# A change to a kernel

A Trainium2 kernel in raw Bass. Each change is traced through the code before it is run; then its result is given, and at the end why.

## The inputs

The reference program's inputs, by name, type and shape:

~~~text
L0_attn_x: float32 [4, 2048, 256]
L0_attn_rkv_w: float32 [1536, 256]
L0_attn_out_w: float32 [256, 512]
L0_attn_time_decay: float32 [256]
L0_attn_time_first: float32 [256]
L0_attn_time_decay_rev: float32 [256]
L0_attn_time_first_rev: float32 [256]
L0_ffn_gate_w: float32 [32, 256]
L0_ffn_gate_b: float32 [32]
L0_ffn_w1: float32 [32, 257, 1024]
L0_ffn_w2: float32 [32, 1025, 256]
L1_attn_wq: float32 [256, 256]
L1_attn_wk: float32 [256, 256]
L1_attn_wv: float32 [256, 256]
L1_ffn_router_prob: float32 [4, 512, 4]
L1_ffn_norm_w: float32 [256]
L1_ffn_norm_b: float32 [256]
L1_ffn_q_w: float32 [256, 256]
L1_ffn_q_b: float32 [256]
L1_ffn_k_w: float32 [256, 256]
L1_ffn_k_b: float32 [256]
L1_ffn_v_w: float32 [256, 256]
L1_ffn_v_b: float32 [256]
L1_ffn_o_w: float32 [256, 256]
L1_ffn_o_b: float32 [256]
~~~

## The kernel

This version passes the check below. Parts that the changes do not touch are left out, as marked.

~~~python
from contextlib import ExitStack
import concourse.bass as bass
from concourse import mybir
F32 = mybir.dt.float32
F32R = mybir.dt.float32r
ALU = mybir.AluOpType
ACT = mybir.ActivationFunctionType
AX_X = mybir.AxisListType.X
P = 128
B, T, D = 4, 2048, 256
TOK = B * T
GT = 512
J = GT // P
NG = TOK // GT
CC = D // P
EPS = 1e-5
def wait(eng, sem, value, step=None):
    if isinstance(value, int):
        if value > 0:
            eng.wait_ge(sem, value)
        return
    eng.wait_ge(sem, value)
    if step is not None:
        eng.sem_inc(step, 1)
# ... lines 25 to 37 left out
    def __init__(self, eng, sem, per_round, step=None):
        self.eng, self.sem, self.per, self.step = eng, sem, per_round, step
# ... lines 40 to 48 left out
    def link(self, ins, apart=False):
# ... lines 50 to 60 left out
    def sb(self, name, shape, dt=F32):
        return self.ctx.enter_context(self.nc.sbuf_tensor(f"{self.tag}_{name}", shape, dt))
    def ps(self, name, shape, dt=F32):
        return self.ctx.enter_context(self.nc.psum_tensor(f"{self.tag}_{name}", shape, dt))
    def sem(self, name):
        self.sems.append(self.nc.alloc_semaphore(name=f"{self.tag}_{name}"))
        return self.sems[-1]
def group(v, g):
    if isinstance(g, int):
        return v[g]
    n = len(v.shape)
    axes = " ".join("abcdef"[:n - 1])
    return v[bass.ds(g, 1)].rearrange(f"o {axes} -> (o a) {' '.join('abcdef'[1:n - 1])}")
def tokens(ap):
    return ap.rearrange("(g j p) n -> g p j n", j=J, p=P)
def held(ap):
    return ap.rearrange("(g p j) n -> g p j n", j=J, p=P)
# ... lines 78 to 80 left out
        ins = nc.vector.bn_stats(stats[:, j, :], src[:, j, :])
    ch.link(ins, apart=True)
    for j in range(J):
        ins = nc.vector.bn_aggr(mv[:, j, :], stats[:, j, :])
# ... lines 85 to 90 left out
        ins = nc.vector.tensor_scalar(dst[:, j, :], src[:, j, :], mv[:, j, 0:1], rstd[:, j:j + 1],
                                      ALU.subtract, ALU.mult)
    return ins
def phase_norm_x(nc, x_v, ident_d, xnT_d):
    NX = 4
    with ExitStack() as ctx:
        m = Mem(nc, ctx, "nx")
        X = [m.sb(f"X{u}", [P, J, D]) for u in range(NX)]
        XN, XT = ([m.sb(f"XN{u}", [P, J, D]) for u in range(2)], [m.sb(f"XT{u}", [P, CC, GT]) for u in range(3)])
# ... lines 100 to 104 left out
        ident = m.sb("ident", [P, P])
        PT = [m.ps(f"PT{u}", [P, CC, GT]) for u in range(2)]
        x_ld = [m.sem(f"x_ld{u}") for u in range(NX)]
        t_st = [m.sem(f"t_st{u}") for u in range(3)]
        const_ld, half_set, stat, var, eps, rs, xn_done, turned, xt = (m.sem(n) for n in (
# ... lines 110 to 196 left out
def phase_attention(nc, tag, H, DH, scale, qk_d, v_d, out_d, ident_d, units=None):
    N = len(units) if units else B * H
    NBLK = T // P
    W = 512
    NCH = T // W
    NQ = 3 * DH
# ... lines 203 to 269 left out
    with ExitStack() as ctx:
# ... lines 271 to 280 left out
        ident = m.sb("ident", [P, P])
        if TWO:
            O = [m.sb(f"O{u}", [P, NBLK, DH]) for u in range(2)]
            REC = [m.sb(f"REC{u}", [P, W // P, NCH]) for u in range(2)]
            FO = [m.sb(f"FO{u}", [P, W]) for u in range(2)]
        else:
# ... lines 287 to 289 left out
            O = [m.sb(f"O{u}", [P, W]) for u in range(2)]
# ... lines 291 to 307 left out
        def set_ones(eng, u):
            for h in HALVES:
                lo = (h + NQ) // 32 * 32
# ... lines 311 to 419 left out
        def _(pool):
# ... lines 421 to 440 left out
            def add(it, i, kb):
# ... lines 442 to 680 left out
def phase_wkv(nc, xnT_d, wT_d, decay_d, first_d, ident_d, ycat_d):
# ... lines 682 to 685 left out
    with ExitStack() as ctx:
# ... lines 687 to 690 left out
        XT = [m.sb(f"XT{u}", [P, CC, T]) for u in range(2)]
# ... lines 692 to 695 left out
        ident = m.sb("ident", [P, P])
# ... lines 697 to 703 left out
        stored, x_ld = ([m.sem(f"{q}{u}") for u in range(2)] for q in ("stored", "x_ld"))
# ... lines 705 to 743 left out
        def _(pe):
            pe.wait_ge(const_ld, 64)
            def project(b, n):
# ... lines 747 to 750 left out
                for q, free in enumerate((dd, v_got, r_got)):
                    row = (dr * 3 + ROW[q]) * D + h * P
                    wait(pe, free, g)
                    for tt in range(TC // 512):
                        t0 = span(dr, c) + tt * 512
# ... lines 756 to 779 left out
        def _(act):
# ... lines 781 to 784 left out
            def weights(b, n):
# ... lines 786 to 789 left out
                nc.scalar.activation(timed(V[s][:, :], dr), PQ[1][:, :], ACT.Copy).then_inc(v_got, 1)
# ... lines 791 to 798 left out
                nc.scalar.activation(E1[s][:, :], DL[s][:, :], ACT.Relu, bias=pc[:, j:j + 1]).then_inc(relu, 1)
# ... lines 800 to 821 left out
        def _(pool):
            for g in range(B * NU):
# ... lines 824 to 828 left out
                nc.gpsimd.tensor_tensor(EV[s][:, :], E2S[s][:, :], V[s][:, :], ALU.mult).then_inc(pv, 1)
                wait(pool, n_put, g - 1)
                wait(pool, ex, 4 * g + 3)
                nc.gpsimd.tensor_tensor(T2[s][:, :], E2[s][:, :], V[s][:, :], ALU.mult).then_inc(pv, 1)
        @block.vector
        def _(dve):
            dve.wait_ge(const_ld, 64)
            dve.wait_ge(w_exp, 1)
            nc.vector.tensor_scalar(w[:, :], w[:, :], -1.0, None, ALU.mult).then_inc(w_ready, 1)
# ... lines 838 to 840 left out
            nc.vector.tensor_tensor(pc[:, :], w[:, :], u_[:, :], ALU.add).then_inc(w_ready, 1)
# ... lines 842 to 867 left out
            def sums(b, n):
# ... lines 869 to 871 left out
                nc.vector.tensor_tensor_scan(NUM[s][:, 1:TC + 1], E1S[s][:, :], EV[s][:, :], NUM[s][:, 0:1],
                                             ALU.mult, ALU.add).then_inc(num_done, 1)
                wait(dve, ex, 4 * g + 4)
                nc.vector.tensor_tensor_scan(DEN[s][:, 1:TC + 1], E1S[s][:, :], E2S[s][:, :], DEN[s][:, 0:1],
                                             ALU.mult, ALU.add).then_inc(den_done, 1)
                wait(dve, n_put, g - 1)
                wait(dve, num_done, g + 1)
                nc.vector.tensor_tensor(T1[s][:, :], E1[s][:, :], NUM[s][:, 0:TC], ALU.mult).then_inc(t1_done, 1)
# ... lines 880 to 882 left out
                nc.vector.tensor_tensor(PD[s][:, :], E1[s][:, :], DEN[s][:, 0:TC], ALU.mult).then_inc(t3_done, 1)
# ... lines 884 to 887 left out
            def denominator(b, n):
                s, g = n % 2, NU * b + n
                wait(dve, t3_done, g + 1)
                nc.vector.tensor_tensor(PD[s][:, :], PD[s][:, :], E2[s][:, :], ALU.add).then_inc(d_done, 1)
                wait(dve, er_min, g + 1)
                wait(dve, d_done, g + 1)
                nc.vector.scalar_tensor_tensor(out=PD[s][:, :], in0=ER[s][:, :], scalar=1.0, in1=PD[s][:, :],
                                               op0=ALU.add, op1=ALU.mult).then_inc(p_done, 1)
            def result(b, n):
# ... lines 897 to 901 left out
                nc.vector.tensor_tensor(timed(Y[s][:, :], dr), NP[:, :], G[s][:, :], ALU.mult).then_inc(y_done, 1)
# ... lines 903 to 916 left out
            denominator(*last)
            result(*last)
EXPERTS = 32
HEADS1, DH1 = 16, 16
HEADS2, DH2 = 8, 32
# ... lines 922 to 934 stand in the diff
        ST0, ST1 = (m.sb(q, [P, J, 6]) for q in ("ST0", "ST1"))
        MV0, MV1 = (m.sb(q, [P, J, 2]) for q in ("MV0", "MV1"))
        VE0, VE1, RS0, RS1, nhalf = (m.sb(q, [P, J]) for q in ("VE0", "VE1", "RS0", "RS1", "nhalf"))
        ident = m.sb("ident", [P, P])
        GW = m.sb("GW", [P, CC, EXPERTS])
        GB = m.sb("GB", [B * EXPERTS, 1])
        PA = [m.ps(f"PA{u}", [P, J, D]) for u in range(2)]
        PT = m.ps("PT", [P, CC, GT])
        PG = m.ps("PG", [B * EXPERTS, GT])
        const_ld, ow_ld, half_set, o_stat, o_var, o_cent, a_done, stat0, stat1, var0, var1, eps0, eps1, rs0, rs1 = (
            m.sem(n) for n in ("const_ld", "ow_ld", "half_set", "o_stat", "o_var", "o_cent", "a_done", "stat0",
                               "stat1", "var0", "var1", "eps0", "eps1", "rs0", "rs1"))
        x_sum, xn_done, half_turned, turned, xt, gated, logits = (m.sem(n) for n in (
            "x_sum", "xn_done", "half_turned", "turned", "xt", "gated", "logits"))
# ... lines 949 to 970 stand in the diff
            for dst, ap in ((ident[:, :], ident_d), (GW[:, :, :], gw_d.rearrange("(c p) n -> p c n", p=P))):
                sp.dma_start(dst, ap).then_inc(const_ld, 16)
            for b in range(B):
                sp.dma_start(GB[b * EXPERTS:(b + 1) * EXPERTS, :], gb_d).then_inc(const_ld, 16)
# ... lines 975 to 981 left out
            for u in range(NX):
                sp.wait_ge(x_st[u], 16 * len(range(u, NGR, NX)))
        @block.gpsimd
        def _(pool):
            nc.gpsimd.memset(nhalf[:, :], -0.5).then_inc(half_set, 1)
            pool.wait_ge(half_set, 1)
            def scale0(g):
                wait(pool, var0, g + 1)
                nc.gpsimd.tensor_scalar(VE0[:, :], MV0[:, :, 1], EPS, None, ALU.add).then_inc(eps0, 1)
                wait(pool, eps0, g + 1)
                nc.gpsimd.tensor_tensor(RS0[:, :], VE0[:, :], nhalf[:, :], ALU.pow).then_inc(rs0, 1)
            def scale1(g):
                wait(pool, var1, g + 1)
                nc.gpsimd.tensor_scalar(VE1[:, :], MV1[:, :, 1], EPS, None, ALU.add).then_inc(eps1, 1)
                wait(pool, eps1, g + 1)
                nc.gpsimd.tensor_tensor(RS1[:, :], VE1[:, :], nhalf[:, :], ALU.pow).then_inc(rs1, 1)
# ... lines 998 to 1003 left out
        def _(pe):
            def source(g):
                u = g % 2
                wait(pe, a_ld[u], 16 * (g // 2 + 1))
                wait(pe, x_sum, g - 1)
                for j in range(J):
                    for q in range(NC):
                        ins = nc.tensor.matmul(PA[u][:, j, :], A[u][:, q, j * P:(j + 1) * P], OC[:, q, :],
                                               start=(q == 0), stop=(q == NC - 1))
                ins.then_inc(a_done, 1)
            def turn(g):
                wait(pe, xn_done, g + 1)
                for c in range(CC):
# ... lines 1017 to 1044 stand in the diff
                for c in range(CC):
                    if c < CC - 1:
# ... lines 1047 to 1065 stand in the diff
                wait(dve, a_done, g + 1)
                for j in range(J):
                    ins = nc.vector.bn_stats(ST0[:, j, :], PA[g % 2][:, j, :])
                ins.then_inc(stat0, 1)
                wait(dve, stat0, g + 1)
                for j in range(J):
                    ins = nc.vector.bn_aggr(MV0[:, j, :], ST0[:, j, :])
                ins.then_inc(var0, 1)
            def add(g):
                u = g % NX
                wait(dve, rs0, g + 1)
                wait(dve, x_ld[u], 16 * (g // NX + 1))
                for j in range(J):
                    ins = nc.vector.scalar_tensor_tensor(out=X[u][:, j, :], in0=PA[g % 2][:, j, :],
                                                         scalar=RS0[:, j:j + 1], in1=X[u][:, j, :],
                                                         op0=ALU.mult, op1=ALU.add)
                ins.then_inc(x_sum, 1)
            def stats_x(g):
                wait(dve, x_sum, g + 1)
                for j in range(J):
                    ins = nc.vector.bn_stats(ST1[:, j, :], X[g % NX][:, j, :])
                ins.then_inc(stat1, 1)
                wait(dve, stat1, g + 1)
                for j in range(J):
                    ins = nc.vector.bn_aggr(MV1[:, j, :], ST1[:, j, :])
                ins.then_inc(var1, 1)
# ... lines 1092 to 1098 stand in the diff
            for q in range(NC):
                ins = nc.vector.bn_stats(OST[:, q, :], OW[:, q, :])
            ins.then_inc(o_stat, 1)
            dve.wait_ge(o_stat, 1)
            for q in range(NC):
                ins = nc.vector.bn_aggr(OMV[:, q, :], OST[:, q, :])
            ins.then_inc(o_var, 1)
            dve.wait_ge(o_var, 1)
            for q in range(NC):
                ins = nc.vector.tensor_scalar(OC[:, q, :], OW[:, q, :], OMV[:, q, 0:1], None, ALU.subtract)
            ins.then_inc(o_cent, 1)
            stats_a(0)
            for g in range(NGR):
                add(g)
                stats_x(g)
                normed(g)
                if g + 1 < NGR:
                    stats_a(g + 1)
def phase_sliced(nc, ao_d, x_d, xnew_d, scales, ident_d, w_d, bias_d, nw_d, nb_d, qk_d, v_d):
    E4 = T // GT
    NGR = B * E4
    H, DH = HEADS2, DH2
    NX = 3
    tag = "r6"
    with ExitStack() as ctx:
        m = Mem(nc, ctx, tag)
        A = [m.sb(f"A{u}", [P, J, D]) for u in range(NX)]
        X = [m.sb(f"X{u}", [P, J, D]) for u in range(NX)]
        XS, XI = ([m.sb(f"{q}{u}", [P, J, D]) for u in range(2)] for q in ("XS", "XI"))
        XT = [m.sb(f"XT{u}", [P, CC, GT]) for u in range(2)]
        ST0, ST1 = (m.sb(q, [P, J, 6]) for q in ("ST0", "ST1"))
        MV0, MV1 = (m.sb(q, [P, J, 2]) for q in ("MV0", "MV1"))
        VE0, RS0 = (m.sb(q, [P, J]) for q in ("VE0", "RS0"))
# ... lines 1132 to 1134 left out
        ident = m.sb("ident", [P, P])
# ... lines 1136 to 1140 left out
        BCE = m.sb("BCE", [P, E4, 2 * CC])
# ... lines 1142 to 1145 left out
        PT = m.ps("PT", [P, CC, GT])
        PO = [m.ps(f"PO{a}", [P, CC, GT]) for a in range(2)]
        PV = m.ps("PV", [P, J, D])
        const_ld, half_set, stat0, stat1, var0, var1, eps0, eps1, rs0, rs1 = (m.sem(n) for n in (
            "const_ld", "half_set", "stat0", "stat1", "var0", "var1", "eps0", "eps1", "rs0", "rs1"))
        nb0_done, x_sum, xs_done, xi_done, turned, xt, proj, vproj = (m.sem(n) for n in (
# ... lines 1152 to 1154 left out
        a_ld, x_ld = ([m.sem(f"{n}{u}") for u in range(NX)] for n in ("a_ld", "x_ld"))
        xs_st, l_st = ([m.sem(f"{n}{u}") for u in range(2)] for n in ("xs_st", "l_st"))
        block = ctx.enter_context(nc.Block())
        def rows(e):
# ... lines 1159 to 1164 left out
        def _(sp):
            def load(g):
                b, e = divmod(g, E4)
                u = g % NX
                wait(sp, x_sum, g - NX + 1)
                sp.dma_start(A[u][:, :, :], ao_d[b][:, e * J:(e + 1) * J, :]).then_inc(a_ld[u], 16)
                wait(sp, xi_done, g - NX + 1)
                wait(sp, xs_done, g - NX + 1)
                sp.dma_start(X[u][:, :, :], group(held(x_d), g)).then_inc(x_ld[u], 16)
            def store(g):
                u = g % 2
                wait(sp, xs_done, g + 1)
                sp.dma_start(group(held(xnew_d), g), XS[u][:, :, :]).then_inc(xs_st[u], 16)
# ... lines 1178 to 1193 left out
            sp.dma_start(ident[:, :], ident_d).then_inc(const_ld, 16)
# ... lines 1195 to 1211 left out
        def _(pool):
            nc.gpsimd.memset(nhalf[:, :, :], -0.5).then_inc(half_set, 1)
            pool.wait_ge(half_set, 1)
            def scale0(g):
                wait(pool, var0, g + 1)
                nc.gpsimd.tensor_scalar(VE0[:, :], MV0[:, :, 1], EPS, None, ALU.add).then_inc(eps0, 1)
                wait(pool, eps0, g + 1)
                nc.gpsimd.tensor_tensor(RS0[:, :], VE0[:, :], nhalf[:, 0, :], ALU.pow).then_inc(rs0, 1)
            def scale1(g):
                wait(pool, var1, g + 1)
                nc.gpsimd.tensor_scalar(VE1[:, 0, :], MV1[:, :, 1], 1.0 + EPS, EPS * EPS, ALU.mult,
                                        ALU.add).then_inc(eps1, 1)
                nc.gpsimd.tensor_scalar(VE1[:, 1, :], MV1[:, :, 1], EPS, None, ALU.add).then_inc(eps1, 1)
                wait(pool, eps1, 2 * g + 2)
                nc.gpsimd.tensor_tensor(scales[:, g, :, :], VE1[:, :, :], nhalf[:, :, :], ALU.pow).then_inc(rs1, 1)
# ... lines 1227 to 1232 left out
        def _(pe):
# ... lines 1234 to 1246 left out
            def turn(g):
                wait(pe, xi_done, g + 1)
                wait(pe, xt, g)
# ... lines 1250 to 1253 left out
                ins.then_inc(turned, 1)
            def project(g):
                e, u = g % E4, g % 2
                ks = rows(e)
                wait(pe, xt, g + 1)
# ... lines 1259 to 1261 left out
                for a in range(2):
                    wait(pe, lo_done, so_far(g - 1, CC * a + (CC if a else len(rows((g - 1) % E4))) - 1))
                    for h in range(CC if a else len(ks)):
                        for c, k in enumerate(ks):
                            lo = a * D + h * P
# ... lines 1267 to 1279 left out
        def _(act):
            def shifted(g):
                u = g % 2
                wait(act, x_sum, g + 1)
                wait(act, nb0_done, g + 1)
                wait(act, xs_st[u], 16 * (g // 2))
                for j in range(J):
                    ins = nc.scalar.activation(XS[u][:, j, :], X[g % NX][:, j, :], ACT.Identity,
                                               bias=NB0[u][:, j:j + 1])
                ins.then_inc(xs_done, 1)
            def copy_turned(g):
                wait(act, turned, g + 1)
                wait(act, vproj, g - 1)
                nc.scalar.activation(XT[g % 2][:, :, :], PT[:, :, :], ACT.Copy).then_inc(xt, 1)
            def high(g):
                e, u = g % E4, g % 2
                wait(act, l_st[u], 80 * (g // 2))
                for a in range(2):
                    wait(act, proj, 2 * g + a + 1)
                    for c in range(CC if a else len(rows(e))):
                        q = a * CC + c
                        nc.scalar.activation(HI[u][:, q, :], PO[a][:, c, :], ACT.Identity,
                                             bias=BCE[:, e, q:q + 1]).then_inc(hi_done, 1)
# ... lines 1303 to 1308 left out
        def _(dve):
            def stats_a(g):
                wait(dve, a_ld[g % NX], 16 * (g // NX + 1))
                for j in range(J):
                    ins = nc.vector.bn_stats(ST0[:, j, :], A[g % NX][:, j, :])
                ins.then_inc(stat0, 1)
                wait(dve, stat0, g + 1)
                for j in range(J):
                    ins = nc.vector.bn_aggr(MV0[:, j, :], ST0[:, j, :])
                ins.then_inc(var0, 1)
            def add(g):
                u = g % NX
                wait(dve, rs0, g + 1)
                wait(dve, x_ld[u], 16 * (g // NX + 1))
# ... lines 1323 to 1325 left out
                ins.then_inc(x_sum, 1)
                wait(dve, xs_done, g - 1)
                nc.vector.scalar_tensor_tensor(out=NB0[g % 2][:, :], in0=MV0[:, :, 0], scalar=-1.0, in1=RS0[:, :],
                                               op0=ALU.mult, op1=ALU.mult).then_inc(nb0_done, 1)
            def stats_x(g):
                wait(dve, x_sum, g + 1)
                for j in range(J):
                    ins = nc.vector.bn_stats(ST1[:, j, :], X[g % NX][:, j, :])
                ins.then_inc(stat1, 1)
                wait(dve, stat1, g + 1)
                for j in range(J):
                    ins = nc.vector.bn_aggr(MV1[:, j, :], ST1[:, j, :])
                ins.then_inc(var1, 1)
            def inner(g):
                u = g % 2
                wait(dve, rs1, g + 1)
                wait(dve, turned, g - 1)
# ... lines 1343 to 1355 left out
            def values(g):
# ... lines 1357 to 1359 left out
                nc.vector.tensor_tensor(VB[u][:, :, :, :], PV[:, :, :].rearrange("p j (h d) -> p h j d", d=DH),
                                        bv, ALU.add).then_inc(v_done, 1)
            stats_a(0)
# ... lines 1363 to 1365 left out
            for c in range(CC):
                nc.vector.tensor_scalar(WS[:, c, :], WQ[:, c, :], NW[:, c:c + 1], None, ALU.mult).then_inc(w_scaled, 1)
            for g in range(NGR):
                add(g)
                stats_x(g)
                if g + 1 < NGR:
                    stats_a(g + 1)
                inner(g)
                if g == 0:
                    dve.wait_ge(b_put, 1)
                    nc.vector.tensor_tensor(BCE[:, :, :],
                                            PO[0][:, 0, 0:E4 * 2 * CC].rearrange("p (e q) -> p e q", q=2 * CC),
                                            BC[:, :].unsqueeze(1).to_broadcast([P, E4, 2 * CC]),
                                            ALU.add).then_inc(b_done, 1)
                    nc.vector.tensor_tensor(BVE[:, :, :], PV[:, :, :],
                                            BV[:, :].unsqueeze(1).to_broadcast([P, E4, D]), ALU.add).then_inc(b_done, 1)
# ... lines 1382 to 1386 left out
            values(NGR - 1)
def phase_rope(nc, routed_d, eo_d, x_d, xnew_d, ident_d, w_d, rope_d, qk_d, v_d):
    E4 = T // GT
    NGR = B * E4
    H, DH = HEADS1, DH1
# ... lines 1392 to 1408 stand in the diff
        ident = m.sb("ident", [P, P])
        MEAN = m.sb("MEAN", [P, P])
        WQ, WC = (m.sb(q, [P, CC, 3 * D]) for q in ("WQ", "WC"))
        ROPE = m.sb("ROPE", [P, NBK, 2, 2, DH // 2])
        COS, SIN = (m.sb(q, [P, NBK, DH // 2, 2]) for q in ("COS", "SIN"))
        TS = [m.sb(f"TS{u}", [P, 2 * D]) for u in range(2)]
        QR = [m.sb(f"QR{u}", [P, J, 2 * D]) for u in range(2)]
        QF = [m.sb(f"QF{u}", [P, GT]) for u in range(2)]
        HI = [m.sb(f"HI{u}", [P, 4, GT], F32R) for u in range(2)]
        LO = [m.sb(f"LO{u}", [P, 4, GT], F32R) for u in range(2)]
        VB = [m.sb(f"VB{u}", [P, H, J, VW]) for u in range(2)]
        PA = m.ps("PA", [P, J, D])
        PT = m.ps("PT", [P, CC, GT])
        QK = [m.ps(f"QK{u}", [P, 2 * D]) for u in range(2)]
        PV = m.ps("PV", [P, 2, D])
        PQ = m.ps("PQ", [P, GT])
# ... lines 1425 to 1432 stand in the diff
        a_ld, x_ld, x_st = ([m.sem(f"{n}{u}") for u in range(NX)] for n in ("a_ld", "x_ld", "x_st"))
        l_st = [m.sem(f"l_st{u}") for u in range(2)]
        block = ctx.enter_context(nc.Block())
        @block.sync
        def _(sp):
# ... lines 1438 to 1445 stand in the diff
                sp.dma_start(X[u][:, :, :], group(held(x_d), g)).then_inc(x_ld[u], 16)
            def store(g):
                wait(sp, x_sum, g + 1)
                sp.dma_start(group(held(xnew_d), g), X[g % NX][:, :, :]).then_inc(x_st[g % NX], 16)
            def store_qkv(g):
                b, e = divmod(g, E4)
# ... lines 1452 to 1454 left out
                sp.dma_start(out[:, :, e * J:(e + 1) * J, :], VB[u][:, :, :, :]).then_inc(l_st[u], 16)
                qk = qk_d.rearrange("a l (b h) d t -> b a l (h d) t", b=B)[b]
                for a in range(2):
                    wait(sp, split_done, 4 * g + 2 * a + 2)
                    for part, tile in enumerate((HI, LO)):
# ... lines 1460 to 1466 stand in the diff
            sp.dma_start(ROPE[:, :, :, :, :], rope_d).then_inc(const_ld, 16)
            load(1)
            for g in range(NGR):
                if g + 2 < NGR:
                    load(g + 2)
# ... lines 1472 to 1476 left out
            for u in range(NX):
                sp.wait_ge(x_st[u], 16 * len(range(u, NGR, NX)))
# ... lines 1479 to 1481 left out
        def _(pool):
# ... lines 1483 to 1486 left out
            ins.then_inc(vb_set, 1)
            pool.wait_ge(vb_set, 1)
            for u in range(2):
                ins = nc.gpsimd.memset(VB[u][:, :, :, DH:DH + 1], 1.0)
# ... lines 1491 to 1498 stand in the diff
                wait(pool, var1, g + 1)
                nc.gpsimd.tensor_scalar(VE1[:, :], MV1[:, :, 1], EPS, None, ALU.add).then_inc(eps1, 1)
                wait(pool, roped, J * (g - 1))
                wait(pool, v_done, 2 * (g - 1))
                wait(pool, eps1, g + 1)
                nc.gpsimd.tensor_tensor(RS1[g % 2][:, :], VE1[:, :], nhalf[:, :], ALU.pow).then_inc(rs1, 1)
# ... lines 1505 to 1525 left out
                    split(g - 1, 3)
            for k in range(4):
                split(NGR - 1, k)
        @block.tensor
# ... lines 1530 to 1541 stand in the diff
                    wait(pe, xt, CC * (g - 1) + c + 1)
                    for j in range(J):
                        ins = nc.tensor.transpose(PT[:, c, j * P:(j + 1) * P],
                                                  X[g % NX][:, j, c * P:(c + 1) * P], ident[:, :])
                    if c < CC - 1:
                        ins.then_inc(half_turned, 1)
                ins.then_inc(turned, 1)
            def project(g, j):
                u = g % 2
                wait(pe, xt, CC * (g + 1))
                wait(pe, roped, J * g + j - 1)
                for c in range(CC):
                    ins = nc.tensor.matmul(QK[j % 2][:, :], XT[u][:, c, j * P:(j + 1) * P], WC[:, c, 0:2 * D],
                                           start=(c == 0), stop=(c == CC - 1))
                ins.then_inc(proj, 1)
            def project_v(g, q):
                u = g % 2
                wait(pe, v_done, 2 * g + q)
                for jj in range(2):
                    j = 2 * q + jj
                    for c in range(CC):
                        ins = nc.tensor.matmul(PV[:, jj, :], XT[u][:, c, j * P:(j + 1) * P], WC[:, c, 2 * D:3 * D],
                                               start=(c == 0), stop=(c == CC - 1))
                ins.then_inc(vproj, 1)
            def turn_qk(g, k):
# ... lines 1567 to 1570 left out
                for j in range(J):
                    ins = nc.tensor.transpose(PQ[:, j * P:(j + 1) * P], QR[u][:, j, k * P:(k + 1) * P], ident[:, :])
# ... lines 1573 to 1601 left out
        def _(act):
            def copy_turned(g):
                for c in range(CC):
                    if c < CC - 1:
                        wait(act, half_turned, g + 1)
                    else:
                        wait(act, turned, g + 1)
                    wait(act, vproj, 2 * (g - 1))
                    nc.scalar.activation(XT[g % 2][:, c, :], PT[:, c, :], ACT.Copy).then_inc(xt, 1)
            def take_qk(g, k):
                wait(act, qk_put, 4 * g + k + 1)
                wait(act, split_done, 4 * g + k - 1)
                nc.scalar.activation(QF[k % 2][:, :], PQ[:, :], ACT.Copy).then_inc(qk_got, 1)
            def values(g, q):
                u = g % 2
                wait(act, vproj, 2 * g + q + 1)
                wait(act, rs1, g + 1)
                wait(act, l_st[u], 80 * (g // 2))
                for jj in range(2):
                    j = 2 * q + jj
# ... lines 1622 to 1630 stand in the diff
                values(g, 0)
                if g > 0:
                    take_qk(g - 1, 2)
                    take_qk(g - 1, 3)
                values(g, 1)
            for k in range(4):
# ... lines 1637 to 1651 stand in the diff
                wait(dve, x_ld[u], 16 * (g // NX + 1))
                for j in range(J):
                    ins = nc.vector.scalar_tensor_tensor(out=X[u][:, j, :], in0=PA[:, j, :], scalar=RS0[:, j:j + 1],
                                                         in1=X[u][:, j, :], op0=ALU.mult, op1=ALU.add)
                ins.then_inc(x_sum, 1)
            def stats_x(g):
                wait(dve, x_sum, g + 1)
                for j in range(J):
                    ins = nc.vector.bn_stats(ST1[:, j, :], X[g % NX][:, j, :])
                ins.then_inc(stat1, 1)
                wait(dve, stat1, g + 1)
                for j in range(J):
                    ins = nc.vector.bn_aggr(MV1[:, j, :], ST1[:, j, :])
                ins.then_inc(var1, 1)
            def rope(g, j):
                u, blk, n = g % 2, J * (g % E4) + j, J * g + j
# ... lines 1668 to 1671 left out
                wait(dve, rs1, g + 1)
                nc.vector.scalar_tensor_tensor(out=ts, in0=qk[:, :, :, ::-1], scalar=RS1[u][:, j:j + 1], in1=sin,
                                               op0=ALU.mult, op1=ALU.mult).then_inc(crossed, 1)
                wait(dve, crossed, n + 1)
                nc.vector.scalar_tensor_tensor(out=qk, in0=qk, scalar=RS1[u][:, j:j + 1], in1=cos,
                                               op0=ALU.mult, op1=ALU.mult).then_inc(direct, 1)
                if j == 0:
# ... lines 1679 to 1685 stand in the diff
            dve.wait_ge(o_stat, 1)
            for b in range(B):
                ins = nc.vector.bn_aggr(OMV[:, b, :], OST[:, b, :])
            ins.then_inc(o_var, 1)
            dve.wait_ge(o_var, 1)
# ... lines 1691 to 1697 stand in the diff
            for c in range(CC):
                nc.vector.tensor_tensor(WC[:, c, 0:2 * D], WQ[:, c, 0:2 * D], QK[0][:, :],
                                        ALU.subtract).then_inc(w_cent, 1)
                nc.vector.tensor_tensor(WC[:, c, 2 * D:3 * D], WQ[:, c, 2 * D:3 * D], PV[:, 0, :],
                                        ALU.subtract).then_inc(w_cent, 1)
            dve.wait_ge(const_ld, 32)
            for r in range(2):
                nc.vector.tensor_copy(COS[:, :, :, r], ROPE[:, :, 0, 1, :]).then_inc(tables, 1)
                nc.vector.tensor_scalar(SIN[:, :, :, r], ROPE[:, :, 1, 1, :], 2.0 * r - 1.0, None,
# ... lines 1707 to 1714 stand in the diff
                    add(g + 1)
                    stats_x(g + 1)
                rope(g, 2)
                rope(g, 3)
def phase_experts(nc, rows, LG, w1_d, w2_d, pick_d, ident_d, w_d, o_d):
    HID = 1024
    NB, HC = T // P, HID // P
    NE = EXPERTS
    EG = NE // 4
    BE = B * NE
    E4 = T // GT
    with ExitStack() as ctx:
# ... lines 1727 to 1737 left out
        held_rows = rows[:, :, :, :].rearrange("p g j d -> p (g j d)")
# ... lines 1739 to 1749 left out
        ident = m.sb("ident", [P, P])
# ... lines 1751 to 1802 left out
        def _(dve):
# ... lines 1804 to 1807 left out
            nc.vector.tensor_scalar(LG[:, :], LG[:, :], rtotal[:, 0:1], None, ALU.mult).then_inc(soft, 1)
# ... lines 1809 to 1849 left out
        def _(act):
            act.wait_ge(nmax_done, 1)
            nc.scalar.activation(LG[:, :], LG[:, :], ACT.Exp, bias=nmax[:, 0:1],
                                 accum_out=total[:, 0:1]).then_inc(exp_done, 1)
# ... lines 1854 to 1914 left out
def phase_final(nc, ao_d, ow_d, ob_d, scales, x_d, out_d):
    E4 = T // GT
    NGR = B * E4
    NX, NZ = 4, 3
    tag = "fin"
    with ExitStack() as ctx:
        m = Mem(nc, ctx, tag)
        AT = [m.sb(f"AT{u}", [P, CC, GT]) for u in range(3)]
        X = [m.sb(f"X{u}", [P, J, D]) for u in range(NX)]
# ... lines 1924 to 1932 left out
        PA = [m.ps(f"PA{u}", [P, J, D]) for u in range(2)]
        ow_ld, ob_ld, half_set, a_done, biased, z_done, rest_done, stat, var, eps, rs, y_done, nb_done, xo_done = (
            m.sem(n) for n in ("ow_ld", "ob_ld", "half_set", "a_done", "biased", "z_done", "rest_done", "stat", "var",
                               "eps", "rs", "y_done", "nb_done", "xo_done"))
        x_ld = [m.sem(f"x_ld{u}") for u in range(NX)]
        a_ld = [m.sem(f"a_ld{u}") for u in range(3)]
# ... lines 1939 to 2017 left out
        def _(dve):
            def add(g):
# ... lines 2020 to 2061 left out
def sandwich(nc, d, out_d):
# ... lines 2063 to 2075 left out
    ident = d["ident"]
    with nc.sbuf_tensor("scales", [P, NG, 2, J], F32) as scales:
        phase_norm_x(nc, tokens(d["x"]), ident, xnT)
        phase_wkv(nc, xnT, d["rkv_w"], d["decay"], d["first"], ident, ycat)
        with nc.sbuf_tensor("rows", [P, NG, J, D], F32) as rows, nc.sbuf_tensor("lg", [B * EXPERTS, T], F32) as lg:
# ... lines 2081 to 2133 left out
~~~

## The check

Each version is built for the chip and then run in the instruction-level simulator with its race detector on. The run must end, and the outputs must be finite and agree with the reference within bounds. A version can fail by a data race, a semaphore race, a deadlock, NaN or inf, wrong values, a read of memory that it has not written, or a refusal by the build. The simulator fills memory that was never written with NaN and refuses most reads of bytes that still belong to an earlier tile.

## Change 1, to the kernel above

~~~diff
--- before.py
+++ after.py
@@ -922,13 +922,14 @@
 def phase_gate(nc, y_d, ow_d, x_d, xnew_d, rows, lg, ident_d, gw_d, gb_d):
     E4 = T // GT
     NGR = B * E4
-    NX, NC = 3, 2 * CC
+    NX, NC, NT = 3, 2 * CC, 2 * B
+    ORDER = [b * E4 + e for e in range(E4) for b in range(B)]
     tag = "r2"
     with ExitStack() as ctx:
         m = Mem(nc, ctx, tag)
         A = [m.sb(f"A{u}", [P, NC, GT]) for u in range(2)]
         X = [m.sb(f"X{u}", [P, J, D]) for u in range(NX)]
-        XT = [m.sb(f"XT{u}", [P, CC, GT]) for u in range(2)]
+        XT = [m.sb(f"XT{u}", [P, CC, GT]) for u in range(NT)]
         OW, OC = (m.sb(q, [P, NC, D]) for q in ("OW", "OC"))
         OST = m.sb("OST", [P, NC, 6])
         OMV = m.sb("OMV", [P, NC, 2])
@@ -949,22 +950,20 @@
         x_ld, x_st = ([m.sem(f"{n}{u}") for u in range(NX)] for n in ("x_ld", "x_st"))
         a_ld = [m.sem(f"a_ld{u}") for u in range(2)]
         block = ctx.enter_context(nc.Block())
-        def experts_of(g):
-            return slice(g // E4 * EXPERTS, (g // E4 + 1) * EXPERTS)
         @block.sync
         def _(sp):
             def load_a(g):
                 wait(sp, a_done, g - 1)
-                sp.dma_start(A[g % 2][:, :, :], group(y_d.rearrange("q p (g t) -> g p q t", t=GT), g))\
+                sp.dma_start(A[g % 2][:, :, :], group(y_d.rearrange("q p (g t) -> g p q t", t=GT), ORDER[g]))\
                     .then_inc(a_ld[g % 2], 16)
             def load_x(g):
                 u = g % NX
                 wait(sp, xn_done, g - NX + 1)
                 wait(sp, x_st[u], 16 * (g // NX))
-                sp.dma_start(X[u][:, :, :], group(tokens(x_d), g)).then_inc(x_ld[u], 16)
+                sp.dma_start(X[u][:, :, :], group(tokens(x_d), ORDER[g])).then_inc(x_ld[u], 16)
             def store(g):
                 wait(sp, x_sum, g + 1)
-                sp.dma_start(group(held(xnew_d), g), X[g % NX][:, :, :]).then_inc(x_st[g % NX], 16)
+                sp.dma_start(group(held(xnew_d), ORDER[g]), X[g % NX][:, :, :]).then_inc(x_st[g % NX], 16)
             sp.dma_start(OW[:, :, :], ow_d.rearrange("(q p) n -> p q n", p=P)).then_inc(ow_ld, 16)
             load_a(0)
             load_x(0)
@@ -1017,28 +1016,29 @@
                     wait(pe, xt, CC * (g - 1) + c + 1)
                     for j in range(J):
                         ins = nc.tensor.transpose(PT[:, c, j * P:(j + 1) * P],
-                                                  rows[:, g, j, c * P:(c + 1) * P], ident[:, :])
+                                                  rows[:, ORDER[g], j, c * P:(c + 1) * P], ident[:, :])
                     if c < CC - 1:
                         ins.then_inc(half_turned, 1)
                 ins.then_inc(turned, 1)
-            def gate(g):
-                wait(pe, xt, CC * (g + 1))
-                wait(pe, logits, g)
+            def gate(e):
+                wait(pe, xt, CC * B * (e + 1))
+                wait(pe, logits, e)
                 for c in range(CC):
-                    ins = nc.tensor.matmul(PG[experts_of(g), :], GW[:, c, :], XT[g % 2][:, c, :],
-                                           start=(c == 0), stop=(c == CC - 1))
+                    for b in range(B):
+                        ins = nc.tensor.matmul(PG[b * EXPERTS:(b + 1) * EXPERTS, :], GW[:, c, :],
+                                               XT[(B * e + b) % NT][:, c, :], start=(c == 0), stop=(c == CC - 1))
                 ins.then_inc(gated, 1)
             pe.wait_ge(o_cent, 1)
             source(0)
             source(1)
             pe.wait_ge(const_ld, 16 * (2 + B))
             for g in range(NGR):
-                if g > 0:
-                    gate(g - 1)
+                if g > 0 and g % B == 0:
+                    gate(g // B - 1)
                 turn(g)
                 if g + 2 < NGR:
                     source(g + 2)
-            gate(NGR - 1)
+            gate(E4 - 1)
         @block.scalar
         def _(act):
             def copy_turned(g):
@@ -1047,19 +1047,18 @@
                         wait(act, half_turned, g + 1)
                     else:
                         wait(act, turned, g + 1)
-                    wait(act, gated, g - 1)
-                    nc.scalar.activation(XT[g % 2][:, c, :], PT[:, c, :], ACT.Copy).then_inc(xt, 1)
-            def take_logits(g):
-                es = experts_of(g)
-                wait(act, gated, g + 1)
-                nc.scalar.activation(lg[es, g % E4 * GT:(g % E4 + 1) * GT], PG[es, :], ACT.Identity,
-                                     bias=GB[es, 0:1]).then_inc(logits, 1)
+                    wait(act, gated, g // B - NT // B + 1)
+                    nc.scalar.activation(XT[g % NT][:, c, :], PT[:, c, :], ACT.Copy).then_inc(xt, 1)
+            def take_logits(e):
+                wait(act, gated, e + 1)
+                nc.scalar.activation(lg[:, e * GT:(e + 1) * GT], PG[:, :], ACT.Identity,
+                                     bias=GB[:, 0:1]).then_inc(logits, 1)
             act.wait_ge(const_ld, 16 * (2 + B))
             for g in range(NGR):
-                if g > 0:
-                    take_logits(g - 1)
+                if g > 0 and g % B == 0:
+                    take_logits(g // B - 1)
                 copy_turned(g)
-            take_logits(NGR - 1)
+            take_logits(E4 - 1)
         @block.vector
         def _(dve):
             def stats_a(g):
@@ -1092,7 +1091,7 @@
             def normed(g):
                 wait(dve, rs1, g + 1)
                 for j in range(J):
-                    ins = nc.vector.tensor_scalar(rows[:, g, j, :], X[g % NX][:, j, :], MV1[:, j, 0:1],
+                    ins = nc.vector.tensor_scalar(rows[:, ORDER[g], j, :], X[g % NX][:, j, :], MV1[:, j, 0:1],
                                                   RS1[:, j:j + 1], ALU.subtract, ALU.mult)
                 ins.then_inc(xn_done, 1)
             dve.wait_ge(ow_ld, 16)
@@ -1392,17 +1391,21 @@
     VW = 32
     NX = 3
     NBK = T // P
+    LANES = (0, 64)
+    ROWS = LANES[-1] + EXPERTS
     tag = "r4"
     with ExitStack() as ctx:
         m = Mem(nc, ctx, tag)
-        A = [m.sb(f"A{u}", [EXPERTS, GT]) for u in range(NX)]
+        A = [m.sb(f"A{u}", [P, GT // 2]) for u in range(NX)]
         X = [m.sb(f"X{u}", [P, J, D]) for u in range(NX)]
         XT = [m.sb(f"XT{u}", [P, CC, GT]) for u in range(2)]
-        O, OC = (m.sb(q, [EXPERTS, B, D]) for q in ("O", "OC"))
-        OST = m.sb("OST", [EXPERTS, B, 6])
-        OMV = m.sb("OMV", [EXPERTS, B, 2])
-        ST0, ST1 = (m.sb(q, [P, J, 6]) for q in ("ST0", "ST1"))
-        MV0, MV1 = (m.sb(q, [P, J, 2]) for q in ("MV0", "MV1"))
+        O, OC = (m.sb(q, [ROWS, B, D]) for q in ("O", "OC"))
+        OST = m.sb("OST", [ROWS, B, 6])
+        OMV = m.sb("OMV", [ROWS, B, 2])
+        SQ = m.sb("SQ", [P, D])
+        SS = m.sb("SS", [P, J])
+        ST1 = m.sb("ST1", [P, J, 6])
+        MV1 = m.sb("MV1", [P, J, 2])
         VE0, VE1, RS0 = (m.sb(q, [P, J]) for q in ("VE0", "VE1", "RS0"))
         RS1 = [m.sb(f"RS1{u}", [P, J]) for u in range(2)]
         nhalf = m.sb("nhalf", [P, J])
@@ -1425,8 +1428,8 @@
         const_ld, w_ld, o_ld, half_set, mean_set, vb_set, o_stat, o_var, o_cent, w_mean, w_cent, tables = (
             m.sem(n) for n in ("const_ld", "w_ld", "o_ld", "half_set", "mean_set", "vb_set", "o_stat", "o_var",
                                "o_cent", "w_mean", "w_cent", "tables"))
-        a_done, stat0, stat1, var0, var1, eps0, eps1, rs0, rs1, x_sum, turned, xt, half_turned = (m.sem(n) for n in (
-            "a_done", "stat0", "stat1", "var0", "var1", "eps0", "eps1", "rs0", "rs1", "x_sum", "turned", "xt",
+        a_done, stat1, var0, var1, eps0, eps1, rs0, rs1, x_sum, turned, xt, half_turned = (m.sem(n) for n in (
+            "a_done", "stat1", "var0", "var1", "eps0", "eps1", "rs0", "rs1", "x_sum", "turned", "xt",
             "half_turned"))
         proj, vproj, crossed, direct, roped, v_done, qk_put, qk_got, hi_done, split_done = (m.sem(n) for n in (
             "proj", "vproj", "crossed", "direct", "roped", "v_done", "qk_put", "qk_got", "hi_done", "split_done"))
@@ -1438,8 +1441,10 @@
             def load(g):
                 b, e = divmod(g, E4)
                 u = g % NX
-                wait(sp, a_done, g - NX + 1)
-                sp.dma_start(A[u][:, :], routed_d[b][:, e * GT:(e + 1) * GT]).then_inc(a_ld[u], 16)
+                wait(sp, a_done, J * (g - NX + 1))
+                for k, lo in enumerate(LANES):
+                    t0 = e * GT + k * GT // 2
+                    sp.dma_start(A[u][lo:lo + EXPERTS, :], routed_d[b][:, t0:t0 + GT // 2]).then_inc(a_ld[u], 16)
                 wait(sp, turned, g - NX + 1)
                 wait(sp, stat1, g - NX + 1)
                 wait(sp, x_st[u], 16 * (g // NX))
@@ -1460,7 +1465,8 @@
                         out = qk[a, part].rearrange("(c p) t -> p c t", p=P)
                         sp.dma_start(out[:, :, e * GT:(e + 1) * GT],
                                      tile[u][:, 2 * a:2 * a + 2, :].bitcast(F32)).then_inc(l_st[u], 16)
-            sp.dma_start(O[:, :, :], eo_d.rearrange("b e d -> e b d")).then_inc(o_ld, 16)
+            for lo in range(0, ROWS, EXPERTS):
+                sp.dma_start(O[lo:lo + EXPERTS, :, :], eo_d.rearrange("b e d -> e b d")).then_inc(o_ld, 16)
             load(0)
             sp.dma_start(WQ[:, :, :], w_d.rearrange("(c p) n -> p c n", p=P)).then_inc(w_ld, 16)
             sp.dma_start(ident[:, :], ident_d).then_inc(const_ld, 16)
@@ -1491,8 +1497,8 @@
             ins.then_inc(vb_set, 1)
             pool.wait_ge(half_set, 1)
             def scale0(g):
-                wait(pool, var0, g + 1)
-                nc.gpsimd.tensor_scalar(VE0[:, :], MV0[:, :, 1], EPS, None, ALU.add).then_inc(eps0, 1)
+                wait(pool, var0, J * (g + 1))
+                nc.gpsimd.tensor_scalar(VE0[:, :], SS[:, :], 1.0 / D, EPS, ALU.mult, ALU.add).then_inc(eps0, 1)
                 wait(pool, eps0, g + 1)
                 nc.gpsimd.tensor_tensor(RS0[:, :], VE0[:, :], nhalf[:, :], ALU.pow).then_inc(rs0, 1)
             def scale1(g):
@@ -1530,12 +1536,13 @@
         def _(pe):
             def source(g):
                 u = g % NX
-                wait(pe, a_ld[u], 16 * (g // NX + 1))
+                wait(pe, a_ld[u], 32 * (g // NX + 1))
                 wait(pe, x_sum, g)
-                for j in range(J):
-                    ins = nc.tensor.matmul(PA[:, j, :], A[u][:, j * P:(j + 1) * P], OC[:, g // E4, :],
-                                           start=True, stop=True)
-                ins.then_inc(a_done, 1)
+                for jj in range(J // 2):
+                    for k, lo in enumerate(LANES):
+                        ins = nc.tensor.matmul(PA[:, k * J // 2 + jj, :], A[u][lo:lo + EXPERTS, jj * P:(jj + 1) * P],
+                                               OC[lo:lo + EXPERTS, g // E4, :], start=True, stop=True)
+                        ins.then_inc(a_done, 1)
             def turn(g):
                 wait(pe, x_sum, g + 1)
                 for c in range(CC):
@@ -1622,9 +1629,19 @@
                     ins = nc.scalar.activation(VB[u][:, :, j, 0:DH], PV[:, jj, :].rearrange("p (h d) -> p h d", d=DH),
                                                ACT.Identity, scale=RS1[u][:, j:j + 1])
                 ins.then_inc(v_done, 1)
+            def squares(g):
+                wait(act, a_done, J * (g + 1))
+                wait(act, eps0, g)
+                for j in range(J):
+                    if j > 0 or g > 0:
+                        wait(act, var0, J * g + j)
+                    nc.scalar.activation(SQ[:, :], PA[:, j, :], ACT.Square, accum_out=SS[:, j:j + 1]).then_inc(var0, 1)
+            squares(0)
             act.wait_ge(vb_set, 2)
             for g in range(NGR):
                 copy_turned(g)
+                if g + 1 < NGR:
+                    squares(g + 1)
                 if g > 0:
                     take_qk(g - 1, 0)
                     take_qk(g - 1, 1)
@@ -1637,15 +1654,6 @@
                 take_qk(NGR - 1, k)
         @block.vector
         def _(dve):
-            def stats_a(g):
-                wait(dve, a_done, g + 1)
-                for j in range(J):
-                    ins = nc.vector.bn_stats(ST0[:, j, :], PA[:, j, :])
-                ins.then_inc(stat0, 1)
-                wait(dve, stat0, g + 1)
-                for j in range(J):
-                    ins = nc.vector.bn_aggr(MV0[:, j, :], ST0[:, j, :])
-                ins.then_inc(var0, 1)
             def add(g):
                 u = g % NX
                 wait(dve, rs0, g + 1)
@@ -1679,7 +1687,7 @@
                     wait(dve, qk_put, 4 * (g - 1))
                 wait(dve, direct, n + 1)
                 nc.vector.tensor_tensor(QR[u][:, j, :], QK[j % 2][:, :], TS[j % 2][:, :], ALU.add).then_inc(roped, 1)
-            dve.wait_ge(o_ld, 16)
+            dve.wait_ge(o_ld, 16 * ROWS // EXPERTS)
             for b in range(B):
                 ins = nc.vector.bn_stats(OST[:, b, :], O[:, b, :])
             ins.then_inc(o_stat, 1)
@@ -1691,7 +1699,6 @@
             for b in range(B):
                 ins = nc.vector.tensor_scalar(OC[:, b, :], O[:, b, :], OMV[:, b, 0:1], None, ALU.subtract)
             ins.then_inc(o_cent, 1)
-            stats_a(0)
             add(0)
             stats_x(0)
             dve.wait_ge(w_mean, 1)
@@ -1707,8 +1714,6 @@
                                         ALU.mult).then_inc(tables, 1)
             dve.wait_ge(tables, 4)
             for g in range(NGR):
-                if g + 1 < NGR:
-                    stats_a(g + 1)
                 rope(g, 0)
                 rope(g, 1)
                 if g + 1 < NGR:
~~~

### Trace

1. Hunks in order.
- `phase_gate` head: `NT = 8`, `ORDER`, `XT` grows to 8 tiles.
- SP: `load_a`, `load_x`, `store` index DRAM by `ORDER[g]`.
- PE: `turn` reads `rows[:, ORDER[g]]`; `gate(e)` writes four partition ranges of `PG`; waits on `xt`, `logits`.
- ACT: `XT[g % NT]`, new `gated` wait; `take_logits(e)` over 128 partitions.
- DVE: `normed` writes `rows[:, ORDER[g]]`.
- `phase_rope`: `A` becomes [128, 256]; `O`, `OC`, `OST`, `OMV` get 96 rows; new `SQ`, `SS`; `ST0`, `MV0`, `stat0` go.
- SP: two DMAs into `A` per load, `a_done` wait scaled by J; three loads of `O`.
- Pool: `scale0` reads `SS`, waits `var0 >= 4(g+1)`.
- PE: `source` matmuls from partitions 0 and 64, each incrementing `a_done`.
- ACT: new `squares`.
- DVE: `stats_a` removed, `o_ld` wait 48.

2. `ORDER`. E4 = 4, so ORDER = [0,4,8,12,1,5,9,13,...,3,7,11,15]. Step g has e = g // 4, b = g % 4. Is the permutation applied everywhere? The `y_d`, `x_d`, `xnew_d` accesses and both `rows` accesses take `ORDER[g]`; slots and semaphores keep g. `gate(e)` reads `XT[(4e+b) % 8]`, written at step g = 4e+b, holding group b·4+e. It lands in `PG[32b:32b+32]`, then `lg[:, e*512:(e+1)*512]`, the place that `experts_of` and `g % E4` gave before.

3. `XT` slots. `xt` rises by 2 per step, so `wait(pe, xt, 8(e+1))` covers steps 0..4e+3. Overwrite: step g = 8 writes `XT[0]`, last read by `gate(0)`; the wait is `gated >= 8//4 - 2 + 1 = 1`. Step 12 waits 2 and writes `XT[4]`, read by `gate(1)`. Step 15 waits 2, `XT[7]`, also `gate(1)`. Steps 0..7 give values of -1 or 0 and write fresh tiles. `gated` sits on the last matmul; the Trainium skill, TensorE: Matmul & The Clock Gate, states that matmuls complete in program order.

4. `PG` accumulation. `PG` is [128, 512] fp32, one bank. Do four open groups clear one another? c = 0 issues four `start=True` matmuls, M = 32, at partitions 0, 32, 64, 96, one quadrant each; c = 1 accumulates. The Trainium skill, PSUM — Partial Sum Buffer, says groups in different quadrants of one bank are independent and that different column tiles may share a bank. All four contract over 128 rows, so they differ in column tile only. Against ACT: `gate(e)` waits `logits >= e`, `take_logits(e)` waits `gated >= e+1`. `GB[:, 0:1]` is loaded in four pieces, covered by `const_ld >= 96`.

5. Gate deadlock? PE at g = 4 runs `gate(0)` needing `xt >= 8`: `copy_turned(0..3)` need only `turn(0..3)`, already issued. ACT at g = 4 runs `take_logits(0)`, then `copy_turned(4)`. At the end `gate(3)` needs `xt >= 32` and `logits >= 3`, given at ACT step 12. No cycle. Space per partition: `rows` 64 KiB, `lg` 8, `scales` 0.5, `A` 16, `X` 12, `XT` 32, `OW`/`OC` 8, small tiles about 1: near 142 KiB, far from the limit.

6. Rope `A` layout. Lane 0 holds tokens 0..255 of the group, lane 64 holds 256..511. `k * J // 2 + jj` is 2k+jj, so `PA[:, j]` gets tokens 256k + 128jj = 128j, as before. Only partitions 0..31 and 64..95 of `A` are written and read. `O` is written at 0, 32, 64, all 96 rows, before `o_ld >= 16*96//32 = 48`; `bn_stats` and `OC` cover 96 rows. Both matmul operands start at the same partition `lo`.

7. `a_ld`: 32 per load, wait `32*(g//3+1)`: g = 0 gives 32, g = 3 gives 64, g = 15 gives 192 on slot 0 after six loads. Can a later load fill the count? `load(3)` waits `a_done >= 4`, that is all of `source(0)`, which has passed its `a_ld` wait. `load(15)` waits 52, the end of `source(12)`. Closed by that line.

8. `PA` banks and row tiles. `PA` is [128, 4, 256] fp32, 4 KiB per partition: j = 0,1 in one bank, j = 2,3 in the next. This takes `PA` as bank aligned; it is the first PSUM tensor and all printed PSUM tensors are multiples of 2 KiB, 16 KiB in total. Issue order: (lane 0, j0), (lane 64, j2), (lane 0, j1), (lane 64, j3). Do two row tiles write one bank? Lane 0 writes only j = 0,1, lane 64 only j = 2,3, so each row tile keeps its own bank. Every matmul is a complete group; the second `start=True` clears bits, not data.

9. `squares` against other users of `PA`. It waits `a_done >= 4(g+1)`, all four writes. DVE `add(g)` reads `PA` after `rs0 >= g+1`, which follows `eps0`, which follows `var0 >= 4(g+1)`, the last Square. So ACT and DVE reads of the banks do not overlap, and the removed `a_done` wait on DVE is replaced by that chain. `source(g+1)` waits `x_sum >= g+1`, after `add(g)`, hence after `squares(g)`. `squares(g+1)` follows `source(g+1)`, hence `add(g)`.

10. `SQ`, `SS`, `VE0`, `RS0`. `SQ` rewrites: g = 0 waits `var0` 1,2,3; g = 1, j = 0 waits 4; g = 15, j = 3 waits 63. Each waits for its predecessor. `SS` rewrite waits `eps0 >= g`, Pool's read in `scale0(g-1)`. `RS0` and `VE0` rewrites in `scale0(g)` follow `squares(g)`, `source(g)`, `x_sum >= g`, so `add(g-1)` has finished; this replaces DVE program order. `accum_out` with a column operand matches `accum_out=total[:, 0:1]` in form, and the instruction offers an accumulator output; whether it starts from zero on each instruction the Trainium skill does not say.

11. Values. `SS/256 + EPS` is the mean square, equal to the variance only at zero mean. `OC` rows have `OMV[:, b, 0:1]` subtracted over D, and each `PA` row is a linear mix of them, so the mean is zero up to rounding. `add` never used `MV0[:, :, 0]`.

12. Rope deadlock? ACT order: `squares(0)`, then `copy_turned(g)`, `squares(g+1)`, `take_qk`, `values(g, ·)`. `squares(g+1)` needs `source(g+1)` and `scale0(g)`. DVE order: `rope(g,0)`, `rope(g,1)`, `add(g+1)`. Before, `stats_a(g+1)` waited on `a_done` ahead of `rope(g,0)`, so `source(g+1)` never depended on rope(g) or anything after it. Could it depend on ACT work now behind `squares(g+1)`, such as `take_qk(g-1, ·)` or `values(g, 0)`? `values(g,0)` needs `vproj`, whose projection shares no printed link with `source`. If `turn_qk(g-1, k≥1)`, which must wait for `PQ` to be read, stood before `source(g+1)` on PE, a cycle would form. The PE loop (lines 1573 to 1601) and the Pool loop (1505 to 1525) are left out. The printed lines show no cycle.

13. Weighing. No printed line yields a race, an unwritten read or a wrong index. The riskiest new access is the pair of row-tile matmuls into `PA`, closed by the index `k * J // 2 + jj`, which separates the lanes by bank; next comes the ACT read of `PA`, closed by `wait(act, a_done, J * (g + 1))` and the `var0` to `rs0` chain. The open points are the unseen PE order in step 12 and the accumulator start in step 10. The forecast is a pass.

Verdict before the run: it passes the check (chance of passing: 70 in 100).

### Result

The version passed the check. It also gave the right result on a Trainium2 chip.

## Why change 1 passed

A near version read memory that it had not written, or went out of bounds:

~~~text
RuntimeError: Attempt to read data for sbuf tensor r4_O (id: 126) accessed memory that's potentially conflicting with
  - rows (line 2084, 
~~~

From that version to this one:

~~~diff
--- before.py
+++ after.py
@@ -1393,4 +1393,5 @@
     NBK = T // P
     LANES = (0, 64)
+    ROWS = LANES[-1] + EXPERTS
     tag = "r4"
     with ExitStack() as ctx:
@@ -1399,7 +1400,7 @@
         X = [m.sb(f"X{u}", [P, J, D]) for u in range(NX)]
         XT = [m.sb(f"XT{u}", [P, CC, GT]) for u in range(2)]
-        O, OC = (m.sb(q, [P, B, D]) for q in ("O", "OC"))
-        OST = m.sb("OST", [P, B, 6])
-        OMV = m.sb("OMV", [P, B, 2])
+        O, OC = (m.sb(q, [ROWS, B, D]) for q in ("O", "OC"))
+        OST = m.sb("OST", [ROWS, B, 6])
+        OMV = m.sb("OMV", [ROWS, B, 2])
         SQ = m.sb("SQ", [P, D])
         SS = m.sb("SS", [P, J])
@@ -1465,5 +1466,5 @@
                         sp.dma_start(out[:, :, e * GT:(e + 1) * GT],
                                      tile[u][:, 2 * a:2 * a + 2, :].bitcast(F32)).then_inc(l_st[u], 16)
-            for lo in LANES:
+            for lo in range(0, ROWS, EXPERTS):
                 sp.dma_start(O[lo:lo + EXPERTS, :, :], eo_d.rearrange("b e d -> e b d")).then_inc(o_ld, 16)
             load(0)
@@ -1687,5 +1688,5 @@
                 wait(dve, direct, n + 1)
                 nc.vector.tensor_tensor(QR[u][:, j, :], QK[j % 2][:, :], TS[j % 2][:, :], ALU.add).then_inc(roped, 1)
-            dve.wait_ge(o_ld, 32)
+            dve.wait_ge(o_ld, 16 * ROWS // EXPERTS)
             for b in range(B):
                 ins = nc.vector.bn_stats(OST[:, b, :], O[:, b, :])
~~~

The weak place is the preparation of `OC` in `phase_rope`. The matmuls need expert rows only at partitions 0..31 and 64..95, but DVE runs `nc.vector.bn_stats(OST[:, b, :], O[:, b, :])` and the centring `tensor_scalar` over every partition of `O`.

In the near version `O` had `P` = 128 rows and `for lo in LANES` loaded two pieces of 32, so partitions 32..63 and 96..127 were never written under the name `r4_O`. Those bytes still belonged to the earlier tile `rows`, as the message says. The message names no instruction; the `bn_stats` line is likely the refused read, being the first printed reader of `O`.

Here `ROWS` = 64 + 32 = 96, and `for lo in range(0, ROWS, EXPERTS)` loads at 0, 32 and 64, which fills all 96 rows. `dve.wait_ge(o_ld, 16 * ROWS // EXPERTS)` waits for 48, all three DMAs. In the original kernel the same `bn_stats` line was safe because `O` had 32 rows and one DMA filled them.

The rule comes from the check and the message: for most reads, these DVE reads of `O` included, every byte read must first be written under that tile's name. `A` keeps unwritten partitions, yet its printed reads are `A[u][lo:lo + EXPERTS, ...]` only. On a chip the near version's stale rows would likely reach no matmul; not run.

The trace in hindsight. Step 6 decided it: `O` "written at 0, 32, 64, all 96 rows" before `o_ld` reaches 48. Step 13 ranked the row-tile matmuls as riskiest and did not list this read among its risks.

Step 8 assumed that `PA` starts on a bank boundary; step 12 left the PE and Pool loops unseen. The pass settles step 12: no cycle forms. The right result on the chip settles step 10 for that run, since `SS` held usable sums, and supports step 8's bank split and step 11's zero-mean argument.

To carry over. When a tile is widened to place operands at separate partition lanes, compare the partitions that its loads write with those that every full-width reader such as `O[:, b, :]` covers, and check that the load semaphore's wait counts all the pieces.
